# A change to a kernel

A Trainium2 kernel in raw Bass. Each change is traced through the code before it is run; then its result is given, and at the end why.

## The inputs

From the reference program:

~~~python
kernel_name = 'mk_hybrid_d1_jaxref_r8_8d0e67'
~~~

The reference program's inputs, by name, type and shape:

~~~text
L0_attn_a_x: float32 [1, 2048, 256]
L0_attn_a_Wq: float32 [256, 256]
L0_attn_a_Wk: float32 [64, 256]
L0_attn_a_Wv: float32 [64, 256]
L0_attn_a_Wo: float32 [256, 256]
L0_attn_a_bo: float32 [256]
L0_attn_a_q_norm_w: float32 [16]
L0_attn_a_k_norm_w: float32 [16]
L0_attn_b_Wa: float32 [256, 256]
L0_attn_b_Wx: float32 [256, 256]
L0_attn_b_ba: float32 [256]
L0_attn_b_bx: float32 [256]
L0_attn_b_Lam: float32 [256]
L0_ffn_gate_weight: float32 [64, 256]
L0_ffn_Wg: float32 [64, 176, 256]
L0_ffn_Wu: float32 [64, 176, 256]
L0_ffn_Wd: float32 [64, 256, 176]
L0_ffn_Sg: float32 [352, 256]
L0_ffn_Su: float32 [352, 256]
L0_ffn_Sd: float32 [256, 352]
~~~

## The kernel

This version passes the check below. Parts that the changes do not touch are left out, as marked.

~~~python
from contextlib import ExitStack
import numpy as np
import concourse.bass as bass
from concourse import mybir
F32 = mybir.dt.float32
BF16 = mybir.dt.bfloat16
U32 = mybir.dt.uint32
I32 = mybir.dt.int32
ALU = mybir.AluOpType
ACT = mybir.ActivationFunctionType
AX = mybir.AxisListType
P = 128
T, C = 2048, 256
NT = T // P
CT = 4
NC = NT // CT
CW = CT * P
CH = C // P
H, G, D = 16, 4, 16
HG = H // G
QK = H + G
NPART = 6
SOFT_CAP = 50.0
E, M, CAP, TOPK, NGRP, TOPG = 64, 176, 96, 6, 8, 3
MH = M // 2
MS = 352
# ... lines 27 to 32 stand in the diff
VCOL = C + E
NACC = 4
YROWS = NACC * T + E
NXP = 2
K0 = NC - 1
QR = 24
BIG, YBIG = 8192.0, 16384.0
GATES = (0, 2, 1, 3)
ZW = 688
VW = 32
LN_EPS, RMS_EPS = 1e-5, 1e-6
def constants():
    p = np.arange(P)
    ident = np.eye(P)
    before = (p[:, None] < p[None, :]) * 1.0
    neg = np.where(p[:, None] > p[None, :], -1e30, 0.0)
    wide = np.zeros((P, 2 * P))
    wide[:, P] = 1.0
    tail = np.where(p[:, None] > np.arange(NT)[None, :], np.exp(-SOFT_CAP), 0.0)
    tail[NT:] = 0.0
    e = np.arange(E)[None, :]
    base = np.broadcast_to(BIG - CAP * e, (P, E))
    lastv = YBIG - (NACC * T + p[:, None] - p[:, None] % NACC)
    ycode = YBIG - NACC * (P * np.arange(NT)[None, :] + p[:, None])
    ybase = np.broadcast_to(YBIG + np.arange(EH)[None, :] % NACC, (P, EH))
    tok = P * np.arange(NT)[None, :] + p[:, None] + 1.0
    parts = [ident, before, neg, wide, tail, base, lastv, ycode, ybase, tok]
    at, where = 0, {}
    for name, a in zip(("ident", "before", "neg", "wide", "tail", "base", "lastv", "ycode", "ybase", "tok"), parts):
        where[name] = (at, at + a.shape[1])
        at += a.shape[1]
# ... lines 64 to 70 left out
def hybrid_kernel(nc, x_d, wqkv_d, wo_d, bo_d, nw_d, gate_d, wgu_d, wd_d, sgu_d, sd_d, wab_d, bab_d,
                  const_d, cs_d, out_d, where):
    with ExitStack() as whole:
        def sem(name):
            return whole.enter_context(nc.semaphore(name))
        def keep(name, shape, dt=F32):
            return whole.enter_context(nc.sbuf_tensor(name, shape, dt))
        buf_d = [nc.dram_tensor(f"expert_in{f}", [E * CAP, RW], F32).ap() for f in range(2)]
        y_d = [nc.dram_tensor(f"expert_out{f}", [YROWS, C], F32).ap() for f in range(2)]
        buf_e = [b.rearrange("(e s) c -> s e c", s=CAP) for b in buf_d]
        xn_d = nc.dram_tensor("normed", [T, C], F32).ap()
        PS = whole.enter_context(nc.psum_tensor("PS", [P, 8, 512], F32))
        X = keep("X", [P, NT, C])
        xnT = keep("xnT", [P, CH, CW])
# ... lines 85 to 93 left out
        sd = keep("sd", [P, SC, C])
# ... lines 95 to 113 left out
        sth = keep("sth", [P, 2, CW])
        sact = keep("sact", [P, SC, CW])
        shared_space = keep("shared_space", [P, NT * QK * D])
        qk = shared_space[:].rearrange("p (t h d) -> p t h d", t=NT, h=QK)
        def routing_space(i, n):
            return shared_space[:, i * CT * E:(i + n) * CT * E].rearrange("p (r e) -> p r e", r=CT)
        ex, wsel, slot, nov, val = (routing_space(i, 1) for i in range(5))
        tw = routing_space(5, 2)
        sta = shared_space[:, 7 * CT * E:7 * CT * E + CW]
        def const(name):
            return consts[:, where[name][0]:where[name][1]]
        x_loaded = [sem(f"x_loaded{c}") for c in range(NC)]
        c_loaded, w_loaded, r_loaded, bo_loaded, wo_loaded, presets, zero_ready = map(
            sem, ("c_loaded", "w_loaded", "r_loaded", "bo_loaded", "wo_loaded", "presets", "zero_ready"))
        xna_ready, xnaT_psum, xnaT_ready, qkv_psum, qkv_copied, bias_added, sums_psum, vrep_ready = map(
            sem, ("xna_ready", "xnaT_psum", "xnaT_ready", "qkv_psum", "qkv_copied", "bias_added", "sums_psum", "vrep_ready"))
        early_exps, early_sel, early_tw, early_tanh = map(sem, ("early_exps", "early_sel", "early_tw", "early_tanh"))
        bab_loaded, wab_loaded = map(sem, ("bab_loaded", "wab_loaded"))
        tails_psum, tails_ready, parts_ready, spare_psum, spare_taken = map(
            sem, ("tails_psum", "tails_ready", "parts_ready", "spare_psum", "spare_taken"))
        scores_ready, tanh_done, exp_done, probs_used, av_copied = map(
            sem, ("scores_ready", "tanh_done", "exp_done", "probs_used", "av_copied"))
        cleared, weights2_loaded, out_stored = map(sem, ("cleared", "weights2_loaded", "out_stored"))
        rows_ready, rowsT_psum, rowsT_ready, logits_psum, shifted_ready, exps_ready = map(
            sem, ("rows_ready", "rowsT_psum", "rowsT_ready", "logits_psum", "shifted_ready", "exps_ready"))
        sel_ready, place_psum, placed, routed, tw_ready, tw_psum, last_taken, wov_copied = map(
            sem, ("sel_ready", "place_psum", "placed", "routed", "tw_ready", "tw_psum", "last_taken", "wov_copied"))
        shared_psum, shared_tanh, shared_act, shared_out, shared_added = map(
            sem, ("shared_psum", "shared_tanh", "shared_act", "shared_out", "shared_added"))
        dispatched = [sem(f"dispatched{i}") for i in range(NXP)]
# ... lines 144 to 149 stand in the diff
        y_sent = [sem(f"y_sent{i}") for i in range(EU)]
        y_ld = [sem(f"y_loaded{i}") for i in range(CT)]
        late_ld = [[sem(f"late_loaded{c}_{i}") for i in range(CT)] for c in range(NC)]
        late_psum, late_summed = map(sem, ("late_psum", "late_summed"))
        o95_loaded, sum_psum, combined = map(sem, ("o95_loaded", "sum_psum", "combined"))
        xr_ready, xrT_psum, xrT_ready, gates_psum, gates_tanh, decay_ready, square_ready = map(
            sem, ("xr_ready", "xrT_psum", "xrT_ready", "gates_psum", "gates_tanh", "decay_ready", "square_ready"))
        root_ready, input_ready, state_ready, state_psum, x3_ready, lam_abs, lam_exp = map(
            sem, ("root_ready", "input_ready", "state_ready", "state_psum", "x3_ready", "lam_abs", "lam_exp"))
        def bcast(ap, axis, shape):
            return ap.unsqueeze(axis).to_broadcast(shape)
        def row_statistics(dve, c):
            for r in range(CT):
                dve.bn_stats(st[:, r, :], X[:, c * CT + r, :])
            dve.drain()
            for r in range(CT):
                dve.bn_aggr(mv[:, r, :], st[:, r, :])
            dve.drain()
            dve.tensor_scalar(ve[:], mv[:, :, 1], LN_EPS, None, ALU.add)
            dve.drain()
            dve.tensor_scalar(rstd[:].bitcast(I32), ve[:].bitcast(I32), -0.5, float(0x5F3759DF), ALU.mult, ALU.add)
            dve.tensor_scalar(ve[:], ve[:], -0.5, None, ALU.mult)
            dve.drain()
            for _ in range(3):
                dve.tensor_tensor(nt[:], rstd[:], rstd[:], ALU.mult)
                dve.drain()
                dve.tensor_tensor(nt[:], nt[:], ve[:], ALU.mult)
                dve.drain()
                dve.scalar_tensor_tensor(rstd[:], nt[:], 1.5, rstd[:], ALU.add, ALU.mult)
# ... lines 179 to 185 left out
        def best_experts(dve):
            dve.tensor_reduce(gs[:, :, 0:NGRP], ex.rearrange("p r (g e) -> p r g e", g=NGRP), AX.X, ALU.max)
            dve.tensor_reduce(rsum[:], ex, AX.X, ALU.add)
# ... lines 189 to 219 left out
        def counted(dve, counts):
            dve.tensor_tensor(slot, counts[:, 0:CT * E].rearrange("p (r e) -> p r e", r=CT), bcast(run[:], 1, [P, CT, E]), ALU.add)
            dve.drain()
            return dve.tensor_tensor(run[:], run[:], counts[:, CT * E:(CT + 1) * E], ALU.add)
        def slot_values(dve, k):
            b, c = k % NXP, k % NC
            dve.scalar_tensor_tensor(nov, slot, CAP - 1.5, selb[:], ALU.is_lt, ALU.mult)
# ... lines 227 to 237 left out
        def destination_rows(dve, k):
            return dve.tensor_scalar(didx[k % NXP][:], v8[:, :, 0:TOPK], -1.0, BIG, ALU.mult, ALU.add)
# ... lines 240 to 243 left out
        def dispatch_rows(pool, k):
# ... lines 245 to 247 left out
            for r in range(CT):
                for j in range(TOPK):
                    pool.indirect_dma_start(
                        out=buf_d[f], out_offset=bass.IndirectOffsetOnAxis(ap=didx[b][:, r, j:j + 1], axis=0),
                        in_=xp[b][:, r, :], in_offset=None, bounds_check=E * CAP - 1, oob_is_err=False)\
                        .then_inc(dispatched[b], 16)
        def store_normed(sp, k):
            sp.wait_ge(rows_ready, k + 1)
            sp.dma_start(xn_d.rearrange("(i p) c -> p i c", p=P)[:, (k % NC) * CT:(k % NC + 1) * CT, :],
                         xp[k % NXP][:, :, 0:C]).then_inc(stored[k % NXP], 16)
        with ExitStack() as ctx:
# ... lines 259 to 278 left out
            QT = sb("QT", [NPART * D, QR, CW], BF16)
# ... lines 280 to 282 left out
            PR = sb("PR", [P, 3, HG, CW])
            av = sb("av", [P, 2, CW])
# ... lines 285 to 305 left out
            def _(sp):
# ... lines 307 to 324 left out
                for k in range(K0):
                    store_normed(sp, k)
                sp.wait_ge(cleared, 64)
            @block.gpsimd
            def _(pool):
# ... lines 330 to 334 left out
                for c in range(NC):
                    pool.wait_ge(xna_ready, c + 1)
                    xc = X[:, CT * c:CT * (c + 1), :]
                    pool.tensor_tensor(xc, xc, bo[:].unsqueeze(1).to_broadcast([P, CT, C]), ALU.add).then_inc(bias_added, 1)
# ... lines 339 to 342 left out
            def _(pe):
# ... lines 344 to 375 left out
                def turn_heads(c, a):
# ... lines 377 to 379 left out
                    for hh in range(2):
                        for r in range(CT):
                            last = pe.transpose(bank[0:NPART * D, hh * CW + r * P:hh * CW + (r + 1) * P],
                                                parts[:, r, 2 * a + hh, :, :].rearrange("p s d -> p (s d)"), identb[:])
# ... lines 384 to 452 left out
                def shared_down(k, i):
                    if i % 2 == 0:
                        down_bank[k] = spare_bank()
                        pe.wait_ge(spare_taken, gate_piece[k, SC - 1] + 1)
                    for m in range(SC):
                        w = SMS[m][1] - SMS[m][0]
                        last = pe.matmul(PS[:, down_bank[k], (i % 2) * C:(i % 2 + 1) * C], sact[0:w, m, i * P:(i + 1) * P],
                                         sd[0:w, m, :], start=(m == 0), stop=(m == SC - 1), skip_group_check=True)
                    if i % 2:
                        last.then_inc(spare_psum, 1)
                def route(k, u, at):
                    for h in range(CH):
                        if u == at["rows"] + h:
                            turn_rows(k, h)
                    if u == at["logits"]:
                        logits(k)
                    for m in range(SC):
                        for j in range(2):
                            if u == at["shared"][m] + j:
                                shared_in(k, m, j)
                    if u == at["place"]:
                        place(k)
                    if u == at["over"]:
                        turn_over(k)
                    for i in range(CT):
                        if u == at["down"] + i:
                            shared_down(k, i)
                def scores(c, g, s):
                    n = first_step(c, g) + s
                    lo, diagonal = cols(c, s), s >= CT * c
                    for pr in range(2):
                        if n:
                            pe.wait_ge(tanh_done, 2 * n + pr - 1)
                        for hh in range(2):
                            bank = S0 + 2 * pr + hh
                            last = pe.matmul(PS[:, bank, lo:CW], KT[:, g, s * P:(s + 1) * P],
                                             QT[:, (H * c + g * HG + 2 * pr + hh) % QR, lo:CW], start=True, stop=not diagonal, skip_group_check=True)
# ... lines 490 to 492 left out
                def values(c, g, s):
# ... lines 494 to 497 left out
                    for j in range(HG):
                        last = pe.matmul(PS[VW * j:VW * (j + 1), AV0 + unit % 2, cols(c, s):CW], V[:, g, s, :],
                                         PR[:, n % 3, j, cols(c, s):CW], start=(s == 0), stop=(s == CT * (c + 1) - 1),
# ... lines 501 to 566 left out
            def _(act):
                act.preload_act_table(ACT.Exp)
                act.wait_ge(presets, 2)
                for c in range(NC):
# ... lines 571 to 573 left out
                    act.activation(xnaT[c % 2][:], PS[:, 2 * (c % 2):2 * (c % 2) + 2, :], ACT.Copy).then_inc(xnaT_ready, 1)
                    for r in range(CT):
                        act.wait_ge(qkv_psum, CT * c + r + 1)
                        act.activation(qk[:, c * CT + r, :, :], PS[:, 4 + r, 0:QK * D].rearrange("p (h d) -> p h d", h=QK), ACT.Copy)
                        act.activation(V[:, :, c * CT + r, 0:D], PS[:, 4 + r, QK * D:(QK + G) * D].rearrange("p (g d) -> p g d", g=G),
                                       ACT.Copy).then_inc(qkv_copied, 1)
                def tanhs(c, g, s):
# ... lines 581 to 583 left out
                    for pr in range(2):
                        act.wait_ge(scores_ready, 2 * n + pr + 1)
                        act.activation(PR[:, n % 3, 2 * pr:2 * pr + 2, cols(c, s):CW], PS[:, S0 + 2 * pr:S0 + 2 * pr + 2, cols(c, s):CW], ACT.Tanh,
                                       scale=1.0 / (SOFT_CAP * D ** 0.5)).then_inc(tanh_done, 1)
                def exps(n, lo):
                    act.wait_ge(tanh_done, 2 * n + 2)
                    act.activation(PR[:, n % 3, :, lo:CW], PR[:, n % 3, :, lo:CW], ACT.Exp, scale=SOFT_CAP).then_inc(exp_done, 1)
# ... lines 591 to 593 left out
                def shared(k, m):
                    n = k * SC + m
                    w = SMS[m][1] - SMS[m][0]
                    act.wait_ge(spare_psum, gate_piece[k, m])
                    if n >= 2:
                        act.wait_ge(spare_taken, gate_piece[(n - 2) // SC, (n - 2) % SC])
                    act.activation(sth[0:w, n % 2, :], PS[0:w, BG0 + (gate_piece[k, m] - 1) % 2, :], ACT.Tanh, scale=0.5)\
                       .then_inc(early_tanh, 1)
                lo = None
                for c in range(NC):
                    for g in range(G):
                        for s in range(CT * (c + 1)):
# ... lines 606 to 610 left out
                            for k in range(K0):
                                if c == routed_in[k]:
                                    if u == route_at[k]["shared"][0]:
                                        row_exps(k)
                                    for m in range(SC):
# ... lines 616 to 619 left out
            def _(dve):
                hd = D // 2
                def statistics(t0, t1):
# ... lines 623 to 631 left out
                    dve.tensor_scalar(v, mva[:, t0:t1, 1], LN_EPS, None, ALU.add)
                    dve.drain()
                    roots(v, r, n)
                def roots(v, r, n):
                    dve.tensor_scalar(r.bitcast(I32), v.bitcast(I32), -0.5, float(0x5F3759DF), ALU.mult, ALU.add)
                    dve.drain()
                    for _ in range(3):
# ... lines 639 to 642 left out
                        dve.scalar_tensor_tensor(r, n, 1.5, r, ALU.add, ALU.mult)
# ... lines 644 to 652 left out
                def lengths(c):
# ... lines 654 to 657 left out
                    dve.tensor_reduce(ms[:], raf, AX.X, ALU.add)
# ... lines 659 to 662 left out
                    dve.tensor_scalar(ri[:], ri[:], D ** -0.5, RMS_EPS, ALU.mult, ALU.add)
# ... lines 664 to 666 left out
                def rotate(c):
# ... lines 668 to 678 left out
                    dve.tensor_tensor(raf, raf, rbf, ALU.add)
# ... lines 680 to 705 left out
                def take_heads(c, a):
                    bank = PS[0:NPART * D, spare_bank(), :].bitcast(BF16).rearrange("p (a n) -> p a n", a=2)
                    q = (H * c + 2 * a) % QR
                    dst = QT[:, q:q + 2, :] if a < H // 2 else KT[:, 2 * a - H:2 * a - H + 2, CW * c:CW * (c + 1)]
                    dve.tensor_copy(dst, bank).then_inc(spare_taken, 1)
                def take_sums(c, g):
# ... lines 712 to 715 left out
                    dve.tensor_tensor(av[:, g % 2, :].rearrange("p (r n) -> p r n", r=CT),
                                      PS[:, AV0 + unit % 2, :].rearrange("p (r n) -> p r n", r=CT),
                                      tails[:, g, CT * c:CT * (c + 1)].unsqueeze(2).to_broadcast([P, CT, P]), ALU.add).then_inc(av_copied, 1)
# ... lines 719 to 730 left out
                def add_output(c, r):
# ... lines 732 to 735 left out
                    dve.tensor_tensor(xt, xt, PS[:, bank, 0:C], ALU.add).then_inc(spare_taken, 1)
# ... lines 737 to 753 left out
                def shared(k, m):
                    w = SMS[m][1] - SMS[m][0]
                    bank = spare_bank()
                    dve.wait_ge(early_tanh, k * SC + m + 1)
                    dve.drain()
                    dve.scalar_tensor_tensor(sta[0:w, :], sth[0:w, (k * SC + m) % 2, :], 1.0, PS[0:w, bank, :], ALU.add, ALU.mult)\
# ... lines 760 to 780 left out
                def take_over(k):
                    bank = spare_bank()
                    dve.tensor_copy(WovT[:, CW * k:CW * (k + 1)], PS[0:E, bank, :])
# ... lines 784 to 787 left out
                def shared_add(k):
                    for i in range(2):
                        bank = spare_bank()
                        xc = X[:, CT * k + 2 * i:CT * k + 2 * i + 2, :].rearrange("p r n -> p (r n)")
                        dve.tensor_tensor(xc, xc, PS[:, bank, :], ALU.add).then_inc(spare_taken, 1)
# ... lines 793 to 802 left out
                dve.tensor_copy(tri[:], const("before"))
# ... lines 804 to 901 left out
                        take_rows(2)
                        divide(3, 1)
                        shift(2)
                        shared(2, 0)
                        choose(2)
                        destinations(2)
                        shared(2, 1)
                        shared(2, 2)
                        take_sums(3, 2)
                        divide(3, 2)
                        take_over(2)
                        shared_add(2)
                take_sums(NC - 1, G - 1)
                divide(NC - 1, G - 1)
                for h in range(CH):
                    take_output(NC - 1, h)
                for r in range(CT):
                    add_output(NC - 1, r)
        wab = keep("wab", [P, CH, 2 * C])
        bab = keep("bab", [P, 3, CH])
        WGU = keep("WGU", [P, EU, CH, 2 * M])
        WD_space = keep("WD_space", [P, EU * 2 * C])
        WD = WD_space[0:MH, :].rearrange("p (e m c) -> p e m c", e=EU, m=2)
        XE = keep("XE", [CAP, 2, EH, RW])
        XT = keep("XT", [P, 2, EH, CH, CAP])
        gth = keep("gth", [MH, 2, 2 * CAP])
        gta = keep("gta", [MH, 2 * CAP])
        ha = keep("ha", [MH, 2, 2, CAP])
# ... lines 930 to 947 stand in the diff
        block = whole.enter_context(nc.Block())
        @block.sync
# ... lines 950 to 960 stand in the diff
                    sp.wait_ge(xt_psum, n - 1)
                    sp.wait_ge(meta_ready, n - 1)
                sp.dma_start(XE[:, h % 2, :, :], buf_e[f][:, EH * h:EH * (h + 1), :]).then_inc(x_ld[h % 2], 16)
            def last_slots(f):
                sp.wait_ge(last_rows, 16 * (f + 1))
                sp.dma_start(buf_d[f].rearrange("(e s) c -> e s c", s=CAP)[:, CAP - 1, :], lrow[:]).then_inc(last_stored, 16)
            def experts(f):
                for b in range(NXP):
                    sp.wait_ge(dispatched[b], 16 * CT * TOPK * chunks_in(b, NC * (f + 1)))
# ... lines 970 to 976 stand in the diff
            def results(f, c):
                n = NC * f + c
                if c == 0:
                    for q in range(EU):
                        sp.wait_ge(y_sent[q], 16 * (E // EU) * (f + 1))
                    sp.dma_start(O95[:], y_d[f][NACC * T:YROWS, :]).then_inc(o95_loaded, 16)
                for r in range(CT):
                    if f == 0 and c:
                        sp.wait_ge(sum_psum, CT * (n - 1) + r + 1)
                    if f and c == 0:
                        sp.wait_ge(sum_psum, CT * (NC - 1) + r + 1)
                    if f and c == NC - 1:
                        sp.wait_ge(late_summed, 1)
                    i = CT * c + r
                    results_tile = late_results[c][:, r, :] if f else GB[:, r, :]
# ... lines 992 to 1009 stand in the diff
                results(1, c)
            for c in range(NC):
                sp.wait_ge(combined, NC + c + 1)
                sp.dma_start(x_rows[:, CT * c:CT * (c + 1), :], X[:, CT * c:CT * (c + 1), :]).then_inc(out_stored, 16)
            sp.wait_ge(out_stored, 16 * NC)
        @block.gpsimd
        def _(pool):
            pool.memset(lrow[:, C:C + E], 1.0)
            pool.memset(lrow[:, VCOL:RW], 0.0)
            pool.drain()
            pool.tensor_copy(lrow[:, VCOL:VCOL + 1], const("lastv")[0:E, :])
            pool.drain()
            def last_slot(f):
                for b in range(NXP):
                    pool.wait_ge(stored[b], 16 * chunks_in(b, NC * (f + 1)))
                pool.wait_ge(last_index, f + 1)
                if f:
                    pool.wait_ge(last_stored, 16 * f)
                pool.indirect_dma_start(out=lrow[:, 0:C], out_offset=None, in_=xn_d,
                                        in_offset=bass.IndirectOffsetOnAxis(ap=lidx[:], axis=0),
                                        bounds_check=T - 1, oob_is_err=False).then_inc(last_rows, 16)
            def send(f, e):
                i = f * E + e
                n, j = i // EH, i % EH
                if j == 0:
                    pool.wait_ge(meta_ready, n + 1)
                pool.wait_ge(out_copied, i + 1)
                if e >= NACC:
                    pool.wait_ge(y_sent[(i - NACC) % EU], 16 * ((i - NACC) // EU + 1))
                pool.indirect_dma_start(
                    out=y_d[f], out_offset=bass.IndirectOffsetOnAxis(ap=yidx[:, n % 4, j:j + 1], axis=0),
                    in_=ob[:, i % EU, :], in_offset=None, bounds_check=YROWS - 1, oob_is_err=False,
                    compute_op=ALU.add)\
                    .then_inc(y_sent[i % EU], 16)
# ... lines 1044 to 1052 left out
        def _(pe):
            def turn_rows(k):
                pe.wait_ge(rows_ready, k + 1)
                if k >= NC:
                    pe.wait_ge(xrT_ready, k - NC + 1)
                for h in range(CH):
                    for r in range(CT):
                        last = pe.transpose(PS[:, T0 + h, r * P:(r + 1) * P], xp[k % NXP][:, r, h * P:(h + 1) * P], const("ident"))
# ... lines 1061 to 1072 left out
            def shared_in(k, m):
                n = k - K0
                lo, hi = SMS[m]
                if m:
                    pe.wait_ge(shared_act, n * SC + m)
# ... lines 1078 to 1084 left out
            def shared_down(k):
                pe.wait_ge(shared_act, (k - K0 + 1) * SC)
                for r in range(CT):
                    for m in range(SC):
                        w = SMS[m][1] - SMS[m][0]
                        last = pe.matmul(PS[:, S0 + r // 2, (r % 2) * C:(r % 2 + 1) * C], sact[0:w, m, r * P:(r + 1) * P],
                                         sd[0:w, m, :], start=(m == 0), stop=(m == SC - 1), skip_group_check=True)
# ... lines 1092 to 1098 left out
                    for j in range(r + 1):
                        pe.matmul(PS[:, PL, r * E:(r + 1) * E], onesb[:] if j < r else tri[:], selb[:, j, :],
                                  start=(j == 0), stop=(j == r), skip_group_check=True)
                for j in range(CT):
                    last = pe.matmul(PS[:, PL, CT * E:(CT + 1) * E], onesb[:], selb[:, j, :], start=(j == 0), stop=(j == CT - 1),
                                     skip_group_check=True)
                last.then_inc(place_psum, 1)
            def turn_over(k):
                pe.wait_ge(tw_ready, k - K0 + 1)
                pe.wait_ge(shifted_ready, k - K0 + 1)
                for r in range(CT):
                    last = pe.transpose(PS[:, LG, r * P:(r + 1) * P], tw[:, r, :], const("ident"))
                last.then_inc(tw_psum, 1)
            def experts(f):
                pe.wait_ge(shared_added, NC * (f + 1) - K0)
                pe.wait_ge(placed, NC * (f + 1) - K0)
                pe.wait_ge(last_taken, NC * (f + 1) - K0)
                pe.wait_ge(wov_copied, NC * (f + 1) - K0)
                if f:
                    pe.wait_ge(x3_ready, NC)
                def turn(h):
                    n = f * NH + h
                    pe.wait_ge(x_ld[h % 2], 16 * (n // 2 + 1))
                    if n >= 2:
                        pe.wait_ge(xt_ready, n - 1)
                    for j in range(EH):
                        for hh in range(CH):
                            last = pe.transpose(PS[:, 2 * (h % 2) + j // 2, ((j % 2) * CH + hh) * CAP:((j % 2) * CH + hh + 1) * CAP],
                                                XE[:, h % 2, j, hh * P:(hh + 1) * P], const("ident")[0:CAP, 0:CAP])
# ... lines 1128 to 1140 stand in the diff
                    i = f * E + e
# ... lines 1142 to 1149 stand in the diff
                for e in range(E):
                    gate_up(e)
                    if e % EH == 1 and e // EH + 1 < NH:
                        turn(e // EH + 1)
                    if e:
                        down(e - 1)
                down(E - 1)
            def combine(f, c):
                n = NC * f + c
                if c:
                    if f:
                        pe.wait_ge(combined, n)
                    else:
                        pe.wait_ge(x3_ready, c)
                else:
                    pe.wait_ge(xt_ready, NH * (f + 1))
                    pe.wait_ge(o95_loaded, 16 * (f + 1))
                for r in range(CT):
                    acc = PS[:, A0 + r // 2, (r % 2) * C:(r % 2 + 1) * C]
                    pe.wait_ge(y_ld[r], 16 * (n + 1))
                    for j in range(NACC):
                        pe.matmul(acc, const("ident"), GB[:, r, j * C:(j + 1) * C], start=(j == 0), stop=False, skip_group_check=True)
                    pe.matmul(acc, WovT[:, (CT * c + r) * P:(CT * c + r + 1) * P], O95[:], start=False, stop=True,
                              skip_group_check=True).then_inc(sum_psum, 1)
            def combine_late(c):
                if c >= 2:
                    pe.wait_ge(combined, NC + c - 1)
                elif c == 0:
# ... lines 1178 to 1184 left out
            def gates(c):
# ... lines 1186 to 1190 left out
                for h in range(CH):
                    for r in range(CT):
                        last = pe.transpose(PS[:, T0 + h, r * P:(r + 1) * P], xr[:, r, h * P:(h + 1) * P], const("ident"))
                last.then_inc(xrT_psum, 1)
                pe.wait_ge(xrT_ready, c + 1)
                if c == 0:
                    pe.wait_ge(wab_loaded, 16)
                pe.wait_ge(combined, c + 1)
                for n, j in enumerate(GATES):
                    if n >= 2:
                        pe.wait_ge(gates_tanh, 4 * c + n - 1)
                    for h in range(CH):
                        last = pe.matmul(PS[:, A0 + n % 2, :], wab[:, h, P * j:P * (j + 1)], xrT[:, h, :],
                                         start=(h == 0), stop=(h == CH - 1))
                    last.then_inc(gates_psum, 1)
            def turn_state(c):
                pe.wait_ge(state_ready, c + 1)
                pe.wait_ge(gates_tanh, 4 * c + 4)
                for r in range(CT):
                    for h in range(CH):
                        last = pe.transpose(PS[:, A0 + r // 2, (r % 2) * C + h * P:(r % 2) * C + (h + 1) * P],
                                            qa_[:, h, r * P:(r + 1) * P], const("ident"))
# ... lines 1213 to 1245 left out
        def _(act):
            act.wait_ge(lam_abs, 1)
            act.activation(lam[:, 1, :], lam[:, 0, :], ACT.Exp, scale=-1.0).then_inc(lam_exp, 1)
            def turned_rows(k):
                n = k - K0
                act.wait_ge(rowsT_psum, n + 1)
                if n:
                    act.wait_ge(shared_psum, n * SC)
                act.activation(xnT[:], PS[:, T0:T0 + 2, :], ACT.Copy).then_inc(rowsT_ready, 1)
# ... lines 1255 to 1257 left out
            def shared(k, m):
                n = (k - K0) * SC + m
                w = SMS[m][1] - SMS[m][0]
                act.wait_ge(shared_psum, n + 1)
                if n >= 2:
                    act.wait_ge(shared_act, n - 1)
                act.activation(sth[0:w, n % 2, :], PS[0:w, S0, :], ACT.Tanh, scale=0.5).then_inc(shared_tanh, 1)
            def over_weights(k):
                f, c = k // NC, k % NC
                act.wait_ge(tw_psum, k - K0 + 1)
                if f:
                    act.wait_ge(sum_psum, CT * (c + 1))
                act.activation(WovT[:, CW * c:CW * (c + 1)], PS[0:E, LG, :], ACT.Copy).then_inc(wov_copied, 1)
            def experts(f):
                def turned(h):
                    n = f * NH + h
                    act.wait_ge(xt_psum, n + 1)
                    for i in range(2):
                        last = act.activation(XT[:, h % 2, 2 * i:2 * i + 2, :, :].rearrange("p a h s -> p (a h s)"),
                                              PS[:, 2 * (h % 2) + i, 0:4 * CAP], ACT.Copy)
                    last.then_inc(xt_ready, 1)
                def gate(e):
                    i = f * E + e
                    act.wait_ge(gu_psum, i + 1)
                    if i >= 2:
                        act.wait_ge(act_ready, i - 1)
                    act.activation(gth[:, e % 2, :], PS[0:MH, 4 + e % 2, 0:2 * CAP], ACT.Tanh, scale=0.5).then_inc(gate_tanh, 1)
                def out(e):
                    i = f * E + e
                    n, j = i // EH, i % EH
                    if j == 0:
                        act.wait_ge(meta_ready, n + 1)
                    if i >= EU:
                        act.wait_ge(y_sent[i % EU], 16 * (i // EU))
                    act.wait_ge(down_psum, i + 1)
                    act.activation(ob[:, i % EU, :], PS[0:CAP, 6 + e % 2, 0:C], ACT.Copy,
                                   scale=wslot[:, n % 4, j:j + 1]).then_inc(out_copied, 1)
                turned(0)
                for e in range(E):
                    gate(e)
                    if e % EH == 1 and e // EH + 1 < NH:
                        turned(e // EH + 1)
                    if e:
                        out(e - 1)
                out(E - 1)
            def gates(c):
                act.wait_ge(xrT_psum, c + 1)
# ... lines 1305 to 1311 stand in the diff
                    act.wait_ge(gates_psum, 4 * c + n + 1)
                    act.activation((ra_ if j < 2 else ia_)[:, j % 2, :], PS[:, A0 + n % 2, :], ACT.Tanh, scale=0.5,
                                   bias=lam[:, 4 + j // 2, j % 2:j % 2 + 1]).then_inc(gates_tanh, 1)
                act.wait_ge(gates_tanh, 4 * c + 4)
                for h in range(CH):
                    last = act.activation(ra_[:, h, :], ra_[:, h, :], ACT.Exp, scale=lam[:, 6, h:h + 1], bias=lam[:, 6, h:h + 1])
# ... lines 1318 to 1324 stand in the diff
            shared(K0, 1)
            over_weights(K0)
            shared(K0, 2)
            experts(0)
            for c in range(NC + 1):
                k = NC + c - 1
                if c:
                    turned_rows(k)
                    shared(k, 0)
                    scores(k)
                if c < NC:
                    gates(c)
                if c:
                    shared(k, 1)
                if c < NC:
                    roots(c)
                if c:
                    shared(k, 2)
                    over_weights(k)
            act.preload_act_table(ACT.Exp)
            experts(1)
        @block.vector
        def _(dve):
            dve.memset(hc[:], 0.0)
            dve.wait_ge(bab_loaded, 16)
            L = bab[:, 2, :]
            dve.scalar_tensor_tensor(lam[:, 0, :], L, -1.0, L, ALU.mult, ALU.max).then_inc(lam_abs, 1)
            dve.tensor_scalar(lam[:, 4, :], bab[:, 0, :], 0.5, None, ALU.mult)
            dve.tensor_scalar(lam[:, 5, :], bab[:, 1, :], 0.5, None, ALU.mult)
            def lambdas():
                dve.wait_ge(lam_exp, 1)
                chain = [lambda: dve.tensor_scalar(lam[:, 2, :], lam[:, 1, :], 2.0, None, ALU.add),
# ... lines 1357 to 1359 left out
                         lambda: dve.tensor_scalar(lam[:, 3, :], lam[:, 2, :], 1 / 17, 1 / 15, ALU.mult, ALU.add)]
# ... lines 1361 to 1363 left out
                for d in (13, 11, 9, 7, 5, 3, 1):
                    dve.tensor_tensor(lam[:, 3, :], lam[:, 3, :], lam[:, 2, :], ALU.mult)
                    dve.drain()
                    dve.tensor_scalar(lam[:, 3, :], lam[:, 3, :], 1.0 / d, None, ALU.add)
# ... lines 1368 to 1371 left out
                dve.tensor_tensor(lam[:, 1, :], lam[:, 1, :], lam[:, 2, :], ALU.add)
# ... lines 1373 to 1385 left out
            def shared(k, m):
                n = (k - K0) * SC + m
# ... lines 1388 to 1392 left out
                dve.scalar_tensor_tensor(sta[0:w, :], sth[0:w, n % 2, :], 1.0, PS[0:w, S0, :], ALU.add, ALU.mult)
                dve.drain()
                dve.scalar_tensor_tensor(sact[0:w, m, :], PS[0:w, S0 + 1, :], 0.5, sta[0:w, :], ALU.mult, ALU.mult)\
                   .then_inc(shared_act, 1)
            def shared_add(k):
# ... lines 1398 to 1400 left out
                dve.tensor_tensor(xc, xc, PS[:, S0:S0 + 2, :].rearrange("p b n -> p (b n)"), ALU.add).then_inc(shared_added, 1)
# ... lines 1402 to 1413 left out
            def destinations(k):
# ... lines 1415 to 1422 left out
                if n:
                    dve.wait_ge(tw_psum, n)
# ... lines 1425 to 1427 left out
            def last_tokens(k):
                dve.wait_ge(tw_psum, k - K0 + 1)
# ... lines 1430 to 1433 left out
                if k % NC == NC - 1:
                    dve.tensor_scalar(lidx[:], runlast[:, 0:1], -1.0, 0.0, ALU.add, ALU.max).then_inc(last_index, 1)
            def slot_meta(f, h):
# ... lines 1437 to 1439 left out
                if n >= 4:
                    for j in range(EH):
                        i = (n - 4) * EH + j
                        dve.wait_ge(y_sent[i % EU], 16 * (i // EU + 1))
                flat = XE[:, h % 2, :, :].rearrange("p j c -> p (j c)")
                w0 = C + EH * h
                dve.tensor_copy(wslot[:, s, :], flat[:, w0:w0 + (EH - 1) * (RW + 1) + 1:RW + 1])
                dve.tensor_tensor(yidx[:, s, :], const("ybase")[0:CAP, :], XE[:, h % 2, :, VCOL], ALU.subtract)\
                   .then_inc(meta_ready, 1)
            def experts(f):
                slot_meta(f, 0)
                for e in range(E):
                    i = f * E + e
                    if e % EH == 2 and e // EH + 1 < NH:
                        slot_meta(f, e // EH + 1)
                    dve.wait_ge(gate_tanh, i + 1)
                    if i >= 2:
                        dve.wait_ge(down_psum, i - 1)
                    bank = PS[0:MH, 4 + e % 2, :]
                    dve.scalar_tensor_tensor(gta[:], gth[:, e % 2, :], 1.0, bank[:, 0:2 * CAP], ALU.add, ALU.mult)
                    dve.drain()
                    dve.scalar_tensor_tensor(ha[:, e % 2, :, :].rearrange("p m s -> p (m s)"), bank[:, 2 * CAP:4 * CAP], 0.5,
                                             gta[:], ALU.mult, ALU.mult).then_inc(act_ready, 1)
                    dve.drain()
            def combine(f, c):
                dve.wait_ge(sum_psum, CT * (NC * f + c + 1))
                xc = X[:, CT * c:CT * (c + 1), :].rearrange("p r n -> p (r n)")
                dve.tensor_tensor(xc, xc, PS[:, A0:A0 + 2, :].rearrange("p b n -> p (b n)"), ALU.add).then_inc(combined, 1)
                dve.drain()
            def combine_late(c):
                rows = late_results[c]
                for r in range(CT):
                    dve.wait_ge(late_ld[c][r], 16)
                    tables = rows[:, r, :].rearrange("p (j q n) -> p j q n", j=NACC // 2, q=2)
                    dve.tensor_tensor(tables[:, :, 0, :], tables[:, :, 0, :], tables[:, :, 1, :], ALU.add)
                dve.drain()
                dve.tensor_tensor(rows[:, :, 0:C], rows[:, :, 0:C], rows[:, :, 2 * C:3 * C], ALU.add)
                dve.drain()
                xc = X[:, CT * c:CT * (c + 1), :]
                dve.tensor_tensor(xc, xc, rows[:, :, 0:C], ALU.add).then_inc(late_summed, 1)
                dve.drain()
                dve.wait_ge(late_psum, c + 1)
                xf = xc.rearrange("p r n -> p (r n)")
                dve.tensor_tensor(xf, xf, PS[:, 4 * (c % 2):4 * (c % 2) + 2, :].rearrange("p b n -> p (b n)"), ALU.add).then_inc(combined, 1)
            def recur_rows(c):
                row_statistics(dve, c)
                if c:
                    dve.wait_ge(xrT_psum, c)
                for r in range(CT):
                    last = normed(dve, c, r, xr[:, r, :])
                last.then_inc(xr_ready, 1)
            def recur_inputs(c):
# ... lines 1492 to 1504 stand in the diff
                last.then_inc(state_ready, 1)
                dve.drain()
                dve.tensor_copy(hc[:], qa_[:, :, CW - 1])
            def recur_add(c):
                dve.wait_ge(state_psum, c + 1)
                xc = X[:, CT * c:CT * (c + 1), :].rearrange("p r n -> p (r n)")
                dve.tensor_tensor(xc, xc, PS[:, A0:A0 + 2, :].rearrange("p b n -> p (b n)"), ALU.add).then_inc(x3_ready, 1)
                dve.drain()
            norm_rows(K0)
            lambdas()
            shift(K0)
            choose(K0)
            destinations(K0)
            shared(K0, 0)
            shared(K0, 1)
            last_tokens(K0)
            shared(K0, 2)
            shared_add(K0)
            experts(0)
            for c in range(NC + 1):
                k = NC + c - 1
                if c:
                    norm_rows(k)
                if c < NC:
                    combine(0, c)
                    recur_rows(c)
                if c:
                    shift(k)
# ... lines 1533 to 1551 left out
def kernel(**inputs):
    import concourse.bacc as bacc
    from concourse.bass_utils import run_bass_kernel_spmd as launch
    def arr(name):
        return np.asarray(inputs["L0_" + name])
# ... lines 1557 to 1560 left out
    laid = [
# ... lines 1562 to 1567 left out
        ("wgu", np.concatenate([Wg, Wu], 1).transpose(0, 2, 1).reshape(E, CH, P, 2 * M).transpose(0, 2, 1, 3)),
        ("wd", Wd.transpose(0, 2, 1).reshape(E, 2, MH, C).transpose(0, 2, 1, 3)),
        ("sgu", halves(np.concatenate([arr("ffn_Sg"), arr("ffn_Su")], 0))),
        ("sd", np.pad(arr("ffn_Sd").T, ((0, SC * P - MS), (0, 0))).reshape(SC, P, C).transpose(1, 0, 2)),
# ... lines 1572 to 1585 left out
~~~

## The check

Each version is built for the chip and then run in the instruction-level simulator with its race detector on. The run must end, and the outputs must be finite and agree with the reference within bounds. A version can fail by a data race, a semaphore race, a deadlock, NaN or inf, wrong values, a read of memory that it has not written, or a refusal by the build. The simulator fills memory that was never written with NaN and refuses most reads of bytes that still belong to an earlier tile.

## Change 1, to the kernel above

~~~diff
--- before.py
+++ after.py
@@ -27,6 +27,9 @@
 SMS = [(0, 128), (128, 256), (256, MS)]
 SC = len(SMS)
 EU = 8
+SPARE, SPARE2 = 10, 4
+EX = SPARE + SPARE2
+WF = CH * 2 * M + 2 * C
 EH = 4
 NH = E // EH
 RW = C + E + 4
@@ -144,6 +147,7 @@
         stored = [sem(f"stored{i}") for i in range(NXP)]
         last_index, last_rows, last_stored = map(sem, ("last_index", "last_rows", "last_stored"))
         w_ld = [sem(f"expert_weights{i}") for i in range(EU)]
+        first_ld = [sem(f"first_weights{x}") for x in range(EX)]
         x_ld = [sem(f"expert_inputs{i}") for i in range(2)]
         xt_psum, xt_ready, gu_psum, gate_tanh, act_ready, down_psum, out_copied, meta_ready = map(
             sem, ("xt_psum", "xt_ready", "gu_psum", "gate_tanh", "act_ready", "down_psum", "out_copied", "meta_ready"))
@@ -930,18 +934,28 @@
         ob = keep("ob", [CAP, EU, C])
         wslot = keep("wslot", [CAP, 4, EH])
         yidx = keep("yidx", [CAP, 4, EH], U32)
-        GB = keep("GB", [P, CT, NACC * C])
+        spare_space = keep("spare_space", [P, SPARE * WF])
+        def place_at(i, n):
+            return spare_space[:, i * CT * C:(i + n) * CT * C]
+        GB = place_at(0, NACC).rearrange("p (r n) -> p r n", r=CT)
+        xr = place_at(NACC, 1).rearrange("p (r c) -> p r c", r=CT)
+        xrT, ra_, ia_, qa_ = (place_at(NACC + i, 1).rearrange("p (h n) -> p h n", h=CH) for i in range(1, 5))
+        def first_weights(x):
+            space, at = (spare_space, x * WF) if x < SPARE else (shared_space, (x - SPARE) * WF)
+            return (space[:, at:at + CH * 2 * M].rearrange("p (h m) -> p h m", h=CH),
+                    space[0:MH, at + CH * 2 * M:at + WF].rearrange("p (m c) -> p m c", m=2))
+        def expert_weights(i):
+            f, e = i // E, i % E
+            if e < EX:
+                wgu, wd = first_weights(e)
+                return wgu, wd, first_ld[e], 32 * (f + 1)
+            j = f * (E - EX) + e - EX
+            return WGU[:, j % EU, :, :], WD[:, j % EU, :, :], w_ld[j % EU], 32 * (j // EU + 1)
         O95 = keep("O95", [E, C])
         result_width = CT * NACC * C
-        late_results = [GB[:], WGU[:].rearrange("p e h m -> p (e h m)")[:, 0:result_width].rearrange("p (r n) -> p r n", r=CT),
-                        WD_space[:, 0:result_width].rearrange("p (r n) -> p r n", r=CT), GB[:]]
-        xr = keep("xr", [P, CT, C])
-        xrT = keep("xrT", [P, CH, CW])
-        ra_ = keep("ra_", [P, CH, CW])
-        ia_ = keep("ia_", [P, CH, CW])
-        qa_ = keep("qa_", [P, CH, CW])
+        late_results = [GB, WGU[:].rearrange("p e h m -> p (e h m)")[:, 0:result_width].rearrange("p (r n) -> p r n", r=CT),
+                        WD_space[:, 0:result_width].rearrange("p (r n) -> p r n", r=CT), GB]
         hc = keep("hc", [P, CH])
-        filler = keep("filler", [P, 3584])
         lam = keep("lam", [P, 8, CH])
         T0, A0, LG, PL, S0 = 0, 2, 4, 5, 6
         x_rows = out_d.rearrange("(i p) c -> p i c", p=P)
@@ -950,11 +964,26 @@
         def _(sp):
             sp.dma_start(bab[:], bab_d).then_inc(bab_loaded, 16)
             def weights(i):
-                q, e = i % EU, i % E
-                if i >= EU:
-                    sp.wait_ge(down_psum, i - EU + 1)
-                sp.dma_start(WGU[:, q, :, :], wgu_d[e]).then_inc(w_ld[q], 16)
-                sp.dma_start(WD[:, q, :, :], wd_d[e]).then_inc(w_ld[q], 16)
+                wgu, wd, loaded, _ = expert_weights(i)
+                f, e = i // E, i % E
+                j = f * (E - EX) + e - EX
+                if e >= EX and j >= EU:
+                    before_f, before_e = (j - EU) // (E - EX), EX + (j - EU) % (E - EX)
+                    sp.wait_ge(down_psum, before_f * E + before_e + 1)
+                sp.dma_start(wgu, wgu_d[e]).then_inc(loaded, 16)
+                sp.dma_start(wd, wd_d[e]).then_inc(loaded, 16)
+            def first_spare(f):
+                if f:
+                    sp.wait_ge(x3_ready, NC)
+                    sp.wait_ge(sum_psum, CT * NC)
+                    sp.wait_ge(combined, NC)
+                for e in range(SPARE):
+                    weights(f * E + e)
+            def first_spare2(f):
+                sp.wait_ge(tw_psum, NC * (f + 1) - K0)
+                sp.wait_ge(shared_act, (NC * (f + 1) - K0) * SC)
+                for e in range(SPARE, EX):
+                    weights(f * E + e)
             def inputs(f, h):
                 n = f * NH + h
                 if n >= 2:
@@ -970,7 +999,9 @@
                 sp.wait_ge(last_stored, 16 * (f + 1))
                 for h in range(3):
                     inputs(f, h)
-                for e in range(EU, E):
+                for h in range(3, (EX + EU - 2) // EH + 2):
+                    inputs(f, h)
+                for e in range(EX + EU, E):
                     if e % EH == 1 and e // EH + 1 < NH:
                         inputs(f, e // EH + 1)
                     weights(f * E + e)
@@ -992,18 +1023,23 @@
                     sp.dma_start(results_tile, y_d[f][NACC * P * i:NACC * P * (i + 1), :].rearrange("(p k) c -> p (k c)", k=NACC))\
                       .then_inc(late_ld[c][r] if f else y_ld[r], 16)
             for q in range(EU):
-                weights(q)
+                weights(EX + q)
+            first_spare(0)
             sp.dma_start(wab[:], wab_d).then_inc(wab_loaded, 16)
             store_normed(sp, K0)
+            first_spare2(0)
             last_slots(0)
             experts(0)
             results(0, 0)
             for q in range(EU):
-                weights(E + q)
+                weights(E + EX + q)
             for c in range(1, NC):
                 results(0, c)
-            for c in range(NC):
+            for c in range(NC - 1):
                 store_normed(sp, NC + c)
+            first_spare(1)
+            store_normed(sp, NC + K0)
+            first_spare2(1)
             last_slots(1)
             experts(1)
             for c in range(NC):
@@ -1128,13 +1164,14 @@
                     last.then_inc(xt_psum, 1)
                 def gate_up(e):
                     i, h = f * E + e, e // EH
-                    pe.wait_ge(w_ld[e % EU], 32 * (i // EU + 1))
+                    wgu, _, loaded, count = expert_weights(i)
+                    pe.wait_ge(loaded, count)
                     pe.wait_ge(xt_ready, f * NH + h + 1)
                     if i >= 2:
                         pe.wait_ge(act_ready, i - 1)
                     for j in range(4):
                         for hh in range(CH):
-                            last = pe.matmul(PS[0:MH, 4 + e % 2, j * CAP:(j + 1) * CAP], WGU[:, e % EU, hh, MH * j:MH * (j + 1)],
+                            last = pe.matmul(PS[0:MH, 4 + e % 2, j * CAP:(j + 1) * CAP], wgu[:, hh, MH * j:MH * (j + 1)],
                                              XT[:, h % 2, e % EH, hh, :], start=(hh == 0), stop=(hh == CH - 1))
                     last.then_inc(gu_psum, 1)
                 def down(e):
@@ -1142,8 +1179,9 @@
                     pe.wait_ge(act_ready, i + 1)
                     if i >= 2:
                         pe.wait_ge(out_copied, i - 1)
+                    wd = expert_weights(i)[1]
                     for m in range(2):
-                        last = pe.matmul(PS[0:CAP, 6 + e % 2, 0:C], ha[:, e % 2, m, :], WD[:, e % EU, m, :],
+                        last = pe.matmul(PS[0:CAP, 6 + e % 2, 0:C], ha[:, e % 2, m, :], wd[:, m, :],
                                          start=(m == 0), stop=(m == 1))
                     last.then_inc(down_psum, 1)
                 turn(0)
@@ -1305,7 +1343,7 @@
                 if c:
                     act.wait_ge(input_ready, c)
                     act.wait_ge(gates_psum, 4 * c)
-                act.activation(xrT[:], PS[:, T0:T0 + 2, :], ACT.Copy).then_inc(xrT_ready, 1)
+                act.activation(xrT, PS[:, T0:T0 + 2, :], ACT.Copy).then_inc(xrT_ready, 1)
                 if c:
                     act.wait_ge(state_ready, c)
                 for n, j in enumerate(GATES):
@@ -1318,7 +1356,7 @@
                 last.then_inc(decay_ready, 1)
             def roots(c):
                 act.wait_ge(square_ready, c + 1)
-                act.activation(qa_[:], qa_[:], ACT.Sqrt, scale=-1.0, bias=1.0).then_inc(root_ready, 1)
+                act.activation(qa_, qa_, ACT.Sqrt, scale=-1.0, bias=1.0).then_inc(root_ready, 1)
             turned_rows(K0)
             scores(K0)
             shared(K0, 0)
@@ -1492,13 +1530,13 @@
                 dve.wait_ge(decay_ready, c + 1)
                 if c:
                     dve.wait_ge(state_psum, c)
-                dve.tensor_tensor(qa_[:], ra_[:], ra_[:], ALU.mult).then_inc(square_ready, 1)
+                dve.tensor_tensor(qa_, ra_, ra_, ALU.mult).then_inc(square_ready, 1)
                 dve.wait_ge(xrT_ready, c + 1)
-                dve.scalar_tensor_tensor(ia_[:], ia_[:], 1.0, xrT[:], ALU.add, ALU.mult).then_inc(input_ready, 1)
+                dve.scalar_tensor_tensor(ia_, ia_, 1.0, xrT, ALU.add, ALU.mult).then_inc(input_ready, 1)
             def recur_states(c):
                 dve.wait_ge(root_ready, c + 1)
                 dve.drain()
-                dve.scalar_tensor_tensor(ia_[:], qa_[:], 0.5, ia_[:], ALU.mult, ALU.mult)
+                dve.scalar_tensor_tensor(ia_, qa_, 0.5, ia_, ALU.mult, ALU.mult)
                 dve.drain()
                 for h in range(CH):
                     last = dve.tensor_tensor_scan(qa_[:, h, :], ra_[:, h, :], ia_[:, h, :], hc[:, h:h + 1], ALU.mult, ALU.add)
~~~

### Trace

1. Diff, in order.
- Constants: SPARE=10, SPARE2=4, EX=14, WF=2·352+512=1216.
- 14 new semaphores `first_ld`.
- `GB`, `xr`, `xrT`, `ra_`, `ia_`, `qa_` become views of the new `spare_space`; `filler` goes. Experts 0–9 load into `spare_space`, 10–13 into `shared_space`, and the rest through the `WGU`/`WD` rings with a new index j.
- SP: `weights` is rewritten; `first_spare` and `first_spare2` are added; inputs 3–6 move ahead of the weight loop; the last normed store moves after `first_spare(1)`.
- PE: `gate_up` and `down` take operands and counts from `expert_weights`.
- ACT and DVE: `[:]` is dropped from views.

2. Space and shapes. `spare_space` is 12160 floats per partition. It replaces GB 4096, five 1024s and filler 3584, which is 12800, so the footprint shrinks by 2560 B. The highest activation view is `place_at(8, 1)`, ending at 9216. Expert 9 ends at 12160. `shared_space` has 16·20·16=5120 columns and expert 13 ends at 4864. Each wgu view is [128,2,352] and each wd view [88,2,256], matching the laid-out arrays. The views are APs, so indexing them or applying `[:]` works. The printed semaphores number 129, or 143 after the change, below the 256 on the core, of which some are reserved.

3. Ring counts. For f=0, j=e-14 runs 0..49; for f=1 it runs 50..99. The first loads, `weights(EX + q)`, have j=0..7 and no wait. Expert 22 has j=8, slot 0, and waits `before_f * E + before_e + 1` = 15, the down of expert 14, the occupant of slot 0. At i=78, j=50 uses slot 2; the predecessor j=42 is expert 56, wait 57. PE waits 32·(50//8+1)=224, and slot 2 has then had j=2,10,18,26,34,42,50, seven loads. At i=86, j=58, the predecessor is j=50 (f=1, expert 14), wait 79. The last, j=99, has predecessor j=91, expert 55 of f=1, wait 120. Each load waits for the down that followed the PE wait on its predecessor, so increments of two loads cannot mix. `first_ld` gets 32 per f.

4. Can SP deadlock in the expert loop? The early range is `range(3, (14+8-2)//4+2)` = 3..6. `inputs(0,6)` waits for 5 transposes and 5 metas. Transpose 4 follows `gate_up(13)`, whose weights were issued before `experts(0)`. Meta 4 is at DVE e=14 and needs y_sent of experts 0–3 only. Then weights(22) waits 15: down(14) follows gate_up(15), whose weights are among 14–21. At e=25, `inputs(0,7)` waits 6 transposes; turn(5) follows gate_up(17), and input 5 is already issued. At e=29, input 8 needs turn(6), after gate_up(21). At e=57 input 15 is issued; at e=61, h=16 fails the bound. Every input 0..15 is loaded exactly once, and each wait points at earlier work. No cycle appears.

5. `first_spare(0)` has no wait. Is the space still busy? Attention buffers belong to the earlier context and block, as do the bytes under `WGU`. Printed block-one DMAs still unfinished, such as `store_normed`, read kept `xp`; the clears are closed by `sp.wait_ge(cleared, 64)`. In the second block the first writers of `spare_space` views are `results(0,0)`, `recur_rows(0)`, the gates and `recur_inputs(0)`, all after the experts, so no user precedes the load.

6. Do GB writes in `results(0,0)` meet readers of first weights? SP waits `y_sent[q], 16 * (E // EU) * (f + 1)` for all eight q, value 128. Each send waits `out_copied`, which waits `down_psum`, so all PE reads of the weights are done. `xr` is written after `combine(0,0)`, which waits `sum_psum` 4, later in PE order than every expert matmul; the skill states that matmuls complete in program order. `xrT` to `qa_` follow from `xr_ready`. Closed.

7. `first_spare(1)` overwrites GB and all recurrence views. `sum_psum` 16 means the last GB matmul is done. `x3_ready` 4 follows `dve.wait_ge(state_psum, c + 1)` with c=3, so PE finished its `qa_` reads. Those follow `state_ready` 4, which follows the roots on ACT, the decay and the uses of `ia_`, `xrT`. The `hc` copy of `qa_` precedes `recur_add(3)` on DVE. The `xr` transposes precede `xrT_psum`, which fed the same chain. Gate matmuls precede `gates_tanh` 16. All readers are covered.

8. Does moving `store_normed(sp, 7)` after that wait create a cycle? `x3_ready` 4 belongs to recurrence chunk 3; its results were issued by `results(0,3)` before. The moved store is of row chunk 7, formed from X chunk 3 after the recurrence. The printed waiter on `stored` needing it is pool `last_slot(1)`. No printed producer of `x3_ready`, `sum_psum` or `combined` needs it. Chunk 6 is still stored ahead.

9. `first_spare2(0)` overwrites `ex`, `wsel`, `slot`, `nov`, `val` (0..1280), `tw` (1280..1792) and `sta` (1792..2304). Waits: `tw_psum` 1 and `shared_act` 3. PE reads of `tw` end with `tw_psum`. The third `shared_act` is on the operation that reads `sta` for m=2. DVE runs `last_tokens(K0)` before `shared(K0, 2)`, so even its unseen middle precedes that increment. Afterwards come `shared_add` and `experts`, whose printed lines do not touch the space. Neither semaphore depends on a later SP instruction.

10. When routing returns, k=4 begins at loop c=1, after `combine(0,0)` waited `sum_psum` 4. All phase-0 matmuls reading experts 10–13 are complete, so the ACT and DVE writes are ordered behind PE.

11. `first_spare2(1)` waits `tw_psum` 5 and `shared_act` 15, which are chunk 7's last values: (8-3)=5 and 5·3=15. The order of `last_tokens(7)` against `shared(7, 2)` is in omitted lines 1533–1551, and the `last_tokens` operands are partly omitted; no fault can be rested there. Printed users of the space are complete by those counts.

12. Late results: GB is written again only after y_sent 256 for every q, past all phase-1 weight reads. The chunk 3 reuse keeps `late_summed` 1, which follows the last read of chunk 0's rows. `WGU` and `WD_space` results follow the same y_sent waits.

13. Forecast: no fault on the printed lines. The riskiest access is the second load of `shared_space` at chunk 7, closed for `tw` by `tw_psum` and for `sta` by `sp.wait_ge(shared_act, (NC * (f + 1) - K0) * SC)`. The residual doubt is the omitted DVE order there. The expected result is a pass.

Verdict before the run: it passes the check (chance of passing: 88 in 100).

### Result

The version passed the check. It also gave the right result on a Trainium2 chip.

## Why change 1 passed

A near version deadlocked:

~~~text
DeadlockException: Deadlock detected!
simulate(): machine quiescent with 7 timeline(s) still parked — deadlock:
  Core 0: PE waits for SP, SP waits for PE.
  Core 0: PE is stuck at I-7557 (EventSemaphore, just before kernel.py:1162): expert_inputs0 (Sem186) is 48 and must be >= 64. SP I-5607 (DMACopy, kernel.py:992) would add 16, but comes 3 instructions after I-5603, where SP is stuck; 10 more instructions would add to it.
  Core 0: SP is stuck at I-5603 (DMACopy, kernel.py:973): down_psum (Sem193) is 20 and must be >= 21. PE I-7569 (Matmult, kernel.py:1184) would add 1, but comes 11 instructions after I-7557, where PE is stuck; 107 more instructions would add to it.
[cut]
~~~

From that version to this one:

~~~diff
--- before.py
+++ after.py
@@ -1000,5 +1000,5 @@
                 for h in range(3):
                     inputs(f, h)
-                for h in range(3, (EX + EU - 1) // EH + 1):
+                for h in range(3, (EX + EU - 2) // EH + 2):
                     inputs(f, h)
                 for e in range(EX + EU, E):
~~~

The easiest place to break is the handover of expert inputs. The weight loop now starts at `EX + EU` = 22, and its first trip with `e % EH == 1` is e=25, which loads input `e // EH + 1` = 7. Inputs 3 to 6 must come from the new early loop. `(EX + EU - 2) // EH + 2` is 7, so `range(3, 7)` gives exactly those.

The near version's bound, `(EX + EU - 1) // EH + 1`, is 6. It issues 3 to 5, and input 6 is loaded by no line. After `gate_up(21)`, PE reaches `turn(6)` and needs `x_ld[0]` at 64. Inputs 0, 2 and 4 have given 48, the printed value. SP, at expert 28 (j=14, predecessor expert 20), needs `down_psum` at 21 and sees 20, because `down(20)` stands behind `turn(6)`. The next increment, I-5607, is likely input 8, three instructions later. That closes the cycle.

In the passing order input 6 waits for five transposes and five metas. Those need only weights 0 to 21, all issued before the loop. The rule comes from the code's counts and the message.

The trace in hindsight. The forecast was right. Step 4 decided it: it derived inputs 3 to 6 from the bound, found input 7 at e=25 and counted each input once. The printed waits match its order: `turn(6)` after `gate_up(21)`, needing 64. Steps 5, 7, 9 and 11 rest partly on left-out lines: where `xp` is kept, the increment of `state_psum`, and the DVE order and operands in `last_tokens`. The simulator pass with the race detector settles that no race was found there in the run; the chip result is separate evidence of right values, and orders nothing by itself.

To carry over. When a preload count shifts the start of a loop that also issues other loads on some trips, list every index the early loop and the remaining trips issue, and check that each appears once before the first wait that needs it.
